# Experts block: triple-buffered staging of the expert weights in memory shared with the accumulators and one residual buffer

A Trainium2 kernel in raw Bass, reviewed for correctness before it was run.

## The reference

~~~python
import numpy as np
import jax
import jax.numpy as jnp
def _softmax(x, axis=-1):
    return jax.nn.softmax(x, axis=axis)
def _gelu(x):
    return jax.nn.gelu(x, approximate=True)
def _silu(x):
    return jax.nn.silu(x)
def _sigmoid(x):
    return jax.nn.sigmoid(x)
def _layernorm(x, axis=-1, eps=1e-05):
    m = jnp.mean(x, axis=axis, keepdims=True)
    v = jnp.var(x, axis=axis, keepdims=True)
    return (x - m) / jnp.sqrt(v + eps)
def _scatter_add(tgt, idx, src, axis=0):
    return tgt.at[idx].add(src)
def _segment_sum(src, seg, n):
    return jax.ops.segment_sum(src, seg, n)
kernel_name = 'mk_adaln_attn_ffn_d1_seqx_r2_4bba6c'
def setup_inputs(seed: int=0):
    np.random.seed(seed)
    _w = jnp.asarray
    def _rec_inputs():
        import jax
        import jax.numpy as jnp
        _rk = jax.random.key(seed)
        x = -0.0002928 + 1 * jax.random.normal(jax.random.fold_in(_rk, 1), (4, 1024, 512), jnp.float32)
        _lenS = 1024 - jax.random.randint(jax.random.fold_in(_rk, 7), (4,), 0, max(1, 1024 // 4) + 1, jnp.int32)
        _lenS2 = 1024 - jax.random.randint(jax.random.fold_in(_rk, 8), (4,), 0, max(1, 1024 // 4) + 1, jnp.int32)
        itok_Sx32_0_1023 = jax.random.randint(jax.random.fold_in(_rk, 12), (1024, 32), 0, 512, jnp.int32)
        condB_uprev = -0.456674 + 0.753242 * jax.random.normal(jax.random.fold_in(_rk, 14), (4,), jnp.float32)
        itok_B_0_8 = jax.random.randint(jax.random.fold_in(_rk, 15), (4,), 0, 9, jnp.int32)
        _validS = jnp.arange(1024)[None, :] < _lenS[:, None]
        _validS2 = jnp.arange(1024)[None, :] < _lenS2[:, None]
        _causal = jnp.tril(jnp.ones((1024, 1024), dtype=bool))
        mask_SxS_bk0 = jnp.logical_not(jnp.broadcast_to(_validS[0:1, :], (1024, 1024)))
        mask_Sx32_bk1 = jnp.ones((1024, 32), dtype=bool)
        return (x, itok_Sx32_0_1023, condB_uprev, itok_B_0_8, mask_SxS_bk0, mask_Sx32_bk1)
    x, itok_Sx32_0_1023, condB_uprev, itok_B_0_8, mask_SxS_bk0, mask_Sx32_bk1 = _rec_inputs()
    def _L0_cond_setup():
        import jax, jax.numpy as jnp
        import numpy as np
        B, S, D, H = (4, 512, 512, 16)
        DH = D // H
        K_SPARSE = 32
        LAMBDA_MAX, ALPHA = (10.0, 5.0)
        SPARSE_THRESHOLD = 1.0
        key = jax.random.key(seed)
        ks = jax.random.split(key, 12)
        x = jax.random.normal(ks[0], (B, S, D), dtype=jnp.float32)
        prior_mask = jax.random.bernoulli(ks[1], 0.1, (S, S))
        prior_indices = jax.random.randint(ks[2], (S, K_SPARSE), 0, S)
        prior_index_mask = jax.random.bernoulli(ks[3], 0.9, (S, K_SPARSE))
        prior_index_mask = prior_index_mask.at[:, 0].set(True)
        u_prev = jax.random.normal(ks[4], (B, 1), dtype=jnp.float32)
        sc = 1.0 / np.sqrt(D)
        Wq = jax.random.normal(ks[5], (D, D), dtype=jnp.float32) * sc
        Wk = jax.random.normal(ks[6], (D, D), dtype=jnp.float32) * sc
        Wv = jax.random.normal(ks[7], (D, D), dtype=jnp.float32) * sc
        Wo = jax.random.normal(ks[8], (D, D), dtype=jnp.float32) * sc
        bq = jnp.zeros((D,), jnp.float32)
        bk = jnp.zeros((D,), jnp.float32)
        bv = jnp.zeros((D,), jnp.float32)
        bo = jnp.zeros((D,), jnp.float32)
        return {'x': x, 'prior_mask': prior_mask, 'prior_indices': prior_indices, 'prior_index_mask': prior_index_mask, 'u_prev': u_prev, 'Wq': Wq, 'bq': bq, 'Wk': Wk, 'bk': bk, 'Wv': Wv, 'bv': bv, 'Wo': Wo, 'bo': bo}
    _L0_cond_all = _L0_cond_setup()
    _L0_cond_in = {k: v for k, v in _L0_cond_all.items() if k in ('Wq', 'bq', 'Wk', 'bk', 'Wv', 'bv', 'Wo', 'bo')}
    del _L0_cond_all
    def _L0_attn_setup():
        import jax, jax.numpy as jnp
        import numpy as np
        EMBED_DIM = 512
        NUM_HEADS = 16
        D_K = EMBED_DIM // NUM_HEADS
        MAX_LEN = 512
        BATCH = 4
        SEQ = 512
        key = jax.random.key(seed)
        ks = jax.random.split(key, 6)
        s = 1.0 / np.sqrt(EMBED_DIM)
        return {'x': jax.random.normal(ks[0], (BATCH, SEQ, EMBED_DIM), jnp.float32), 'Wq': jax.random.normal(ks[1], (EMBED_DIM, EMBED_DIM), jnp.float32) * s, 'bq': jnp.zeros((EMBED_DIM,), jnp.float32), 'Wk': jax.random.normal(ks[2], (EMBED_DIM, EMBED_DIM), jnp.float32) * s, 'bk': jnp.zeros((EMBED_DIM,), jnp.float32), 'Wv': jax.random.normal(ks[3], (EMBED_DIM, EMBED_DIM), jnp.float32) * s, 'bv': jnp.zeros((EMBED_DIM,), jnp.float32), 'Wo': jax.random.normal(ks[4], (EMBED_DIM, EMBED_DIM), jnp.float32) * s, 'bo': jnp.zeros((EMBED_DIM,), jnp.float32), 'rel_table': jax.random.normal(ks[5], (2 * MAX_LEN - 1, D_K), jnp.float32)}
    _L0_attn_all = _L0_attn_setup()
    _L0_attn_in = {k: v for k, v in _L0_attn_all.items() if k in ('Wq', 'bq', 'Wk', 'bk', 'Wv', 'bv', 'Wo', 'bo', 'rel_table')}
    del _L0_attn_all
    def _L0_cond2_setup():
        import jax, jax.numpy as jnp
        import numpy as np
        LN_EPS = 1e-05
        key = jax.random.key(seed)
        ks = jax.random.split(key, 8)
        B, S, H, A, L = (32, 1024, 512, 128, 10)
        return {'hidden_states': jax.random.normal(ks[0], (B, S, H), dtype=jnp.float32), 'language_ids': jax.random.randint(ks[1], (B,), 0, L, dtype=jnp.int64), 'W1': jax.random.normal(ks[2], (L, H, A), dtype=jnp.float32) * (1.0 / np.sqrt(H)), 'b1': jnp.zeros((L, A), dtype=jnp.float32), 'W2': jax.random.normal(ks[3], (L, A, H), dtype=jnp.float32) * (1.0 / np.sqrt(A)), 'b2': jnp.zeros((L, H), dtype=jnp.float32), 'gamma': jnp.ones((L, H), dtype=jnp.float32), 'beta': jnp.zeros((L, H), dtype=jnp.float32)}
    _L0_cond2_all = _L0_cond2_setup()
    _L0_cond2_in = {k: v for k, v in _L0_cond2_all.items() if k in ('W1', 'b1', 'W2', 'b2', 'gamma', 'beta')}
    del _L0_cond2_all
    def _L0_ffn_setup():
        import jax, jax.numpy as jnp
        import numpy as np
        D_MODEL = 512
        N_EXPERTS = 8
        TOP_K = 2
        B, S = (4, 1024)
        key = jax.random.key(seed)
        k_x, k_g, k_w = jax.random.split(key, 3)
        x = jax.random.normal(k_x, (B, S, D_MODEL), dtype=jnp.float32)
        gate_w = jax.random.normal(k_g, (N_EXPERTS, D_MODEL), dtype=jnp.float32) * (1.0 / np.sqrt(D_MODEL))
        bound = float(np.sqrt(6.0 / (D_MODEL + D_MODEL)))
        weight = jax.random.uniform(k_w, (N_EXPERTS, D_MODEL, D_MODEL), dtype=jnp.float32, minval=-bound, maxval=bound)
        return {'x': x, 'gate_w': gate_w, 'weight': weight}
    _L0_ffn_all = _L0_ffn_setup()
    _L0_ffn_in = {k: v for k, v in _L0_ffn_all.items() if k in ('gate_w', 'weight')}
    del _L0_ffn_all
    return {'x': x, 'itok_Sx32_0_1023': itok_Sx32_0_1023, 'condB_uprev': condB_uprev, 'itok_B_0_8': itok_B_0_8, 'mask_SxS_bk0': mask_SxS_bk0, 'mask_Sx32_bk1': mask_Sx32_bk1, 'L0_cond_Wq': _L0_cond_in['Wq'], 'L0_cond_bq': _L0_cond_in['bq'], 'L0_cond_Wk': _L0_cond_in['Wk'], 'L0_cond_bk': _L0_cond_in['bk'], 'L0_cond_Wv': _L0_cond_in['Wv'], 'L0_cond_bv': _L0_cond_in['bv'], 'L0_cond_Wo': _L0_cond_in['Wo'], 'L0_cond_bo': _L0_cond_in['bo'], 'L0_attn_Wq': _L0_attn_in['Wq'], 'L0_attn_bq': _L0_attn_in['bq'], 'L0_attn_Wk': _L0_attn_in['Wk'], 'L0_attn_bk': _L0_attn_in['bk'], 'L0_attn_Wv': _L0_attn_in['Wv'], 'L0_attn_bv': _L0_attn_in['bv'], 'L0_attn_Wo': _L0_attn_in['Wo'], 'L0_attn_bo': _L0_attn_in['bo'], 'L0_attn_rel_table': _L0_attn_in['rel_table'], 'L0_cond2_W1': _L0_cond2_in['W1'], 'L0_cond2_b1': _L0_cond2_in['b1'], 'L0_cond2_W2': _L0_cond2_in['W2'], 'L0_cond2_b2': _L0_cond2_in['b2'], 'L0_cond2_gamma': _L0_cond2_in['gamma'], 'L0_cond2_beta': _L0_cond2_in['beta'], 'L0_ffn_gate_w': _L0_ffn_in['gate_w'], 'L0_ffn_weight': _L0_ffn_in['weight']}
def reference(x, itok_Sx32_0_1023, condB_uprev, itok_B_0_8, mask_SxS_bk0, mask_Sx32_bk1, L0_cond_Wq, L0_cond_bq, L0_cond_Wk, L0_cond_bk, L0_cond_Wv, L0_cond_bv, L0_cond_Wo, L0_cond_bo, L0_attn_Wq, L0_attn_bq, L0_attn_Wk, L0_attn_bk, L0_attn_Wv, L0_attn_bv, L0_attn_Wo, L0_attn_bo, L0_attn_rel_table, L0_cond2_W1, L0_cond2_b1, L0_cond2_W2, L0_cond2_b2, L0_cond2_gamma, L0_cond2_beta, L0_ffn_gate_w, L0_ffn_weight):
    import jax
    import jax.numpy as jnp
    def _L0_cond_ref(x, prior_mask, prior_indices, prior_index_mask, u_prev, Wq, bq, Wk, bk, Wv, bv, Wo, bo):
        import jax, jax.numpy as jnp
        import numpy as np
        B, S, D, H = (4, 512, 512, 16)
        DH = D // H
        K_SPARSE = 32
        LAMBDA_MAX, ALPHA = (10.0, 5.0)
        SPARSE_THRESHOLD = 1.0
        Bb, Ss, Dd = x.shape
        scale = 1.0 / jnp.sqrt(jnp.asarray(DH, x.dtype))
        def proj(W, b):
            return (x @ W.T + b).reshape(Bb, Ss, H, DH).transpose(0, 2, 1, 3)
        Q, K, V = (proj(Wq, bq), proj(Wk, bk), proj(Wv, bv))
        lam = LAMBDA_MAX * jnp.exp(-ALPHA * u_prev.reshape(Bb))
        use_sparse = lam >= SPARSE_THRESHOLD
        scores = jnp.einsum('bhqd,bhkd->bhqk', Q, K) * scale
        prior_bias = jnp.where(prior_mask[:Ss, :Ss], 0.0, -1.0).astype(x.dtype)
        bias = lam[:, None, None, None] * prior_bias[None, None]
        dense_out = jnp.einsum('bhqk,bhkd->bhqd', jax.nn.softmax(scores + bias, axis=-1), V)
        idx = prior_indices[:Ss]
        Kg = K[:, :, idx]
        Vg = V[:, :, idx]
        s_scores = jnp.einsum('bhsd,bhskd->bhsk', Q, Kg) * scale
        s_scores = jnp.where(prior_index_mask[:Ss][None, None], s_scores, jnp.asarray(-jnp.inf, x.dtype))
        sparse_out = jnp.einsum('bhsk,bhskd->bhsd', jax.nn.softmax(s_scores, axis=-1), Vg)
        out = jnp.where(use_sparse[:, None, None, None], sparse_out, dense_out)
        out = out.transpose(0, 2, 1, 3).reshape(Bb, Ss, Dd)
        return out @ Wo.T + bo
    def _L0_attn_ref(x, Wq, bq, Wk, bk, Wv, bv, Wo, bo, rel_table):
        import jax, jax.numpy as jnp
        import numpy as np
        EMBED_DIM = 512
        NUM_HEADS = 16
        D_K = EMBED_DIM // NUM_HEADS
        MAX_LEN = 512
        BATCH = 4
        SEQ = 512
        b, n, e = x.shape
        h, d = (NUM_HEADS, D_K)
        def proj(W, bias):
            y = jnp.einsum('bne,fe->bnf', x, W) + bias
            return y.reshape(b, n, h, d).transpose(0, 2, 1, 3)
        Q = proj(Wq, bq)
        K = proj(Wk, bk)
        V = proj(Wv, bv)
        scores_content = jnp.einsum('bhid,bhjd->bhij', Q, K)
        pos = jnp.arange(n)
        rel_pos = jnp.clip(pos[:, None] - pos[None, :] + MAX_LEN - 1, 0, 2 * MAX_LEN - 2)
        rel_emb = rel_table[rel_pos]
        scores_pos = jnp.einsum('bhid,ijd->bhij', Q, rel_emb)
        scores = (scores_content + scores_pos) / np.sqrt(d).astype(np.float32)
        attn = jax.nn.softmax(scores, axis=-1)
        out = jnp.einsum('bhij,bhjd->bhid', attn, V)
        out = out.transpose(0, 2, 1, 3).reshape(b, n, e)
        return jnp.einsum('bne,fe->bnf', out, Wo) + bo
    def _L0_cond2_ref(hidden_states, language_ids, W1, b1, W2, b2, gamma, beta):
        import jax, jax.numpy as jnp
        import numpy as np
        LN_EPS = 1e-05
        w1 = W1[language_ids]
        w2 = W2[language_ids]
        h = jnp.einsum('bsh,bha->bsa', hidden_states, w1) + b1[language_ids][:, None, :]
        h = jax.nn.relu(h)
        adapted = jnp.einsum('bsa,bah->bsh', h, w2) + b2[language_ids][:, None, :]
        x = hidden_states + adapted
        mean = jnp.mean(x, axis=-1, keepdims=True)
        var = jnp.mean(jnp.square(x - mean), axis=-1, keepdims=True)
        normed = (x - mean) * jax.lax.rsqrt(var + LN_EPS)
        return normed * gamma[language_ids][:, None, :] + beta[language_ids][:, None, :]
    def _L0_ffn_ref(x, gate_w, weight):
        import jax, jax.numpy as jnp
        import numpy as np
        D_MODEL = 512
        N_EXPERTS = 8
        TOP_K = 2
        B, S = (4, 1024)
        logits = jnp.einsum('bsd,ed->bse', x, gate_w)
        topk_vals, topk_idx = jax.lax.top_k(logits, TOP_K)
        topk_weights = jax.nn.softmax(topk_vals, axis=-1)
        one_hot = jax.nn.one_hot(topk_idx, N_EXPERTS, dtype=x.dtype)
        weights_full = jnp.einsum('bsk,bske->bse', topk_weights, one_hot)
        expert_out = jnp.einsum('bsd,edh->bseh', x, weight)
        out = jnp.einsum('bse,bseh->bsh', weights_full, expert_out)
        return out
    x = x + _L0_attn_ref(_L0_cond_ref(x, mask_SxS_bk0, itok_Sx32_0_1023, mask_Sx32_bk1, condB_uprev[:, None], L0_cond_Wq, L0_cond_bq, L0_cond_Wk, L0_cond_bk, L0_cond_Wv, L0_cond_bv, L0_cond_Wo, L0_cond_bo), L0_attn_Wq, L0_attn_bq, L0_attn_Wk, L0_attn_bk, L0_attn_Wv, L0_attn_bv, L0_attn_Wo, L0_attn_bo, L0_attn_rel_table)
    x = x + _L0_ffn_ref(_L0_cond2_ref(x, itok_B_0_8, L0_cond2_W1, L0_cond2_b1, L0_cond2_W2, L0_cond2_b2, L0_cond2_gamma, L0_cond2_beta), L0_ffn_gate_w, L0_ffn_weight)
    return x
_drawn_inputs = setup_inputs
def setup_inputs(seed=0):
    import zlib
    import numpy as np
    out = dict(_drawn_inputs(seed))
    spreads = {'L0_cond_bq': (0.0, 0.1),
     'L0_cond_bk': (0.0, 0.8),
     'L0_cond_bv': (0.0, 0.1),
     'L0_cond_bo': (0.0, 0.1),
     'L0_attn_bq': (0.0, 0.8),
     'L0_attn_bk': (0.0, 0.8),
     'L0_attn_bv': (0.0, 0.1),
     'L0_attn_bo': (0.0, 0.1),
     'L0_cond2_b1': (0.0, 0.1),
     'L0_cond2_b2': (0.0, 0.1),
     'L0_cond2_gamma': (1.0, 0.2),
     'L0_cond2_beta': (0.0, 0.1)}
    factors = {'L0_attn_Wq': 2.894, 'L0_attn_Wk': 3.531, 'L0_attn_rel_table': 5.639}
    for name, (base, spread) in spreads.items():
        noise = np.random.default_rng([zlib.crc32(name.encode()), seed]).standard_normal(out[name].shape)
        drawn = base * np.exp(spread * noise) if base else spread * noise
        out[name] = jnp.asarray(drawn.astype(out[name].dtype))
    for name, factor in factors.items():
        out[name] = (out[name] * factor).astype(out[name].dtype)
    return out
~~~

## The kernel before

This version passed the check below.

Parts that the change does not touch are left out, as marked.

~~~python
from contextlib import ExitStack
import concourse.bass as bass
from concourse import mybir
F32 = mybir.dt.float32
F32R = mybir.dt.float32r
F16 = mybir.dt.float16
BF16 = mybir.dt.bfloat16
I32 = mybir.dt.int32
U8 = mybir.dt.uint8
U32 = mybir.dt.uint32
ALU = mybir.AluOpType
ACT = mybir.ActivationFunctionType
P = 128
B, S, D = 4, 1024, 512
H, DH = 16, 32
HG = P // DH
NG = H // HG
KT = D // P
CH = 512
NQ = S // P
NI = B * NG
SCALE = float(DH) ** -0.5
NSPARSE = 32
LAM_MAX, ALPHA, THRESHOLD = 10.0, 5.0, 1.0
MAXLEN = 512
NREL = 2 * MAXLEN - 1
RELW = 2 * S
UW = S + P
NE, TOPK = 8, 2
LANGS, AD = 10, 128
LN_EPS = 1e-5
MASKED = -1e30
ONE = 1
class Memory:
# ... lines 35 to 38 left out
    def sb(self, name, shape, dt=F32):
        return self.ctx.enter_context(self.nc.sbuf_tensor(f"{self.tag}_{name}", shape, dt))
    def ps(self, name, shape, dt=F32):
        return self.ctx.enter_context(self.nc.psum_tensor(f"{self.tag}_{name}", shape, dt))
    def sem(self, name):
        self.sems.append(self.nc.alloc_semaphore(f"{self.tag}_{name}"))
# ... lines 45 to 48 left out
def prior_block(nc, io, bias_d):
    NSAME = 8
    with ExitStack() as ctx:
# ... lines 52 to 83 left out
        with nc.Block() as block:
            @block.sync
            def _(sp):
                for dst, src in (
                    (iota1[:, :], io["iota1"]),
                    (named_i[:, :, :], io["prior_idx"].rearrange("(t p) j -> p t j", p=P)),
# ... lines 90 to 93 left out
                ):
                    sp.dma_start(dst, src).then_inc(loaded, 16)
                for t in range(NQ):
                    for b in range(B):
# ... lines 98 to 176 left out
def projection_block(nc, io, tag, source, weights, biases, out, q_d, k_d, v_d):
    wq_d, wk_d, wv_d = weights
    stages = (["o"] if out else []) + ["q", "k", "v"]
    with ExitStack() as ctx:
        m = Memory(nc, ctx, tag)
        w_in = [m.sb(f"w_in{i}", [P, KT, D]) for i in range(2)]
        w_hi = {n: m.sb(f"w{n}_hi", [P, KT, D], F32R) for n in stages}
        w_lo = {n: m.sb(f"w{n}_lo", [P, KT, D], F32R) for n in stages}
        cols = m.sb("cols", [P, 4, KT])
        x_in = [m.sb(f"x_in{s}", [P, KT, CH]) for s in range(2)]
# ... lines 187 to 190 left out
        NST = 4
# ... lines 192 to 194 left out
        NBANK = 4
        bank = [m.ps(f"bank{i}", [P, CH]) for i in range(NBANK)]
        w_loaded = [m.sem(f"w_loaded{i}") for i in range(2)]
        w_hi_done, w_lo_done, cols_loaded = m.sem("w_hi_done"), m.sem("w_lo_done"), m.sem("cols_loaded")
        x_loaded = [m.sem(f"x_loaded{s}") for s in range(2)]
        x_hi_done = m.sem("x_hi_done")
# ... lines 201 to 207 left out
        GT = len(body)
        exported = [g for g, (_, n, _) in enumerate(body) if n != "o"]
        with_hi = [g for g, (_, n, _) in enumerate(body) if n != "v"]
        NEX, NHI = len(exported), len(with_hi)
        w_d = {"o": out[0] if out else None, "q": wq_d, "k": wk_d, "v": wv_d}
        bias_col = {"o": 1, "q": 2, "k": 3}
        with nc.Block() as block:
# ... lines 215 to 224 left out
            def _(sp):
                for n, src in enumerate(biases):
                    sp.dma_start(cols[:, n, :], src).then_inc(cols_loaded, 16)
                for n, name in enumerate(stages):
                    sp.wait_ge(w_lo_done, max(0, n - 1))
                    sp.dma_start(w_in[n % 2][:, :, :], w_d[name].rearrange("(k p) n -> p k n", p=P))\
                        .then_inc(w_loaded[n % 2], 16)
                with sp.Fori(0, B) as b:
                    for e, g in enumerate(exported):
# ... lines 234 to 251 left out
            def _(act):
                for n, name in enumerate(stages):
                    act.wait_ge(w_loaded[n % 2], 16 * (n // 2 + 1))
                    act.activation(w_hi[name][:, :, :], w_in[n % 2][:, :, :], ACT.Identity)\
                        .then_inc(w_hi_done, 1)
                act.wait_ge(cols_loaded, 16 * len(biases))
                def split(b, s):
                    act.wait_ge(x_loaded[s], b * 16 + 16)
                    act.wait_ge(chunk_done[s], b + ONE)
                    for k in range(KT):
                        act.activation(x_hi[s][:, k, :], x_in[s][:, k, :], ACT.Identity,
                                       bias=cols[:, 0, k:k + 1]).then_inc(x_hi_done, 1)
                with act.Fori(0, B) as b:
                    split(b, 0)
                    for g, (s, name, j) in enumerate(body):
# ... lines 267 to 270 left out
                        if name != "o":
                            e = exported.index(g)
                            act.wait_ge(stored[e % NST], b * (32 * NEX // NST) + (32 * (e // NST) + ONE))
                            dst = st_hi[e % NST][:, :]
                        else:
                            dst = c_hi[:, j, :]
                        act.wait_ge(group_done, b * GT + (g + 1))
                        act.activation(dst, bank[g % NBANK][:, :], ACT.Identity,
                                       bias=cols[:, bias_col[name], j:j + 1]).then_inc(hi_done, 1)
            @block.vector
            def _(dve):
                for n, name in enumerate(stages):
                    dve.wait_ge(w_hi_done, n + 1)
                    dve.tensor_tensor(w_lo[name][:, :, :], w_in[n % 2][:, :, :],
                                      w_hi[name][:, :, :].bitcast(F32), ALU.subtract).then_inc(w_lo_done, 1)
                dve.wait_ge(cols_loaded, 16 * len(biases))
                dve.sem_inc(bank_free, NBANK)
                def split(b, s):
# ... lines 289 to 295 left out
                with dve.Fori(0, B) as b:
                    split(b, 0)
                    for g, (s, name, j) in enumerate(body):
                        if g == GT // 4:
                            split(b, 1)
                        src = bank[g % NBANK][:, :]
                        if name == "v":
                            e = exported.index(g)
                            dve.wait_ge(stored[e % NST], b * (32 * NEX // NST) + (32 * (e // NST) + ONE))
                            dve.wait_ge(group_done, b * GT + (g + 1))
                            dve.tensor_copy(st_v[e % NST][:, :], src).then_inc(bank_free, 1)
                            continue
                        if name == "o":
# ... lines 309 to 312 left out
                        dve.wait_ge(hi_done, b * NHI + (with_hi.index(g) + 1))
                        dve.scalar_tensor_tensor(out=lo, in0=src, scalar=cols[:, bias_col[name], j:j + 1],
                                                 in1=hi.bitcast(F32), op0=ALU.add, op1=ALU.subtract)\
                            .then_inc(bank_free, 1)
            @block.tensor
            def _(pe):
                pe.wait_ge(w_lo_done, len(stages))
                with pe.Fori(0, B) as b:
                    for g, (s, name, j) in enumerate(body):
                        if g % len(groups) == 0:
                            pe.wait_ge(x_lo_done[s], b + (1 + ONE))
                        if out and g % len(groups) == 4:
                            pe.wait_ge(bank_free, b * GT + (NBANK + g))
                        pe.wait_ge(bank_free, b * GT + (g + 1))
# ... lines 327 to 329 left out
                        for k in range(KT):
                            for wa, xa in ((w_hi, a_hi), (w_hi, a_lo), (w_lo, a_hi)):
                                if name == "v":
                                    lhs, rhs = xa[:, k, tile], wa[name][:, k, :]
# ... lines 334 to 336 left out
                                last = pe.matmul(bank[g % NBANK][:, :], lhs, rhs, start=first,
                                                 stop=(k == KT - 1 and wa is w_lo))
                        last.then_inc(group_done, 1)
                        if g % len(groups) == len(groups) - 1:
                            pe.drain().then_inc(chunk_done[s], 1)
def attention_block(nc, io, tag, q_d, k_d, v_d, o_d, bias_d=None, skew_d=None):
    rel = skew_d is not None
    NT = 2 * NQ
    NU = NT * HG
    NIT = NI // 2
    LAG = 2
    NRING = 3
    NP = 4
    NADD = 4 if rel else 2
    ULAG = 6
    RLAG = 2
    NUS = 4
    NSK = skew_d.shape[0] if rel else 0
# ... lines 355 to 369 left out
    STEPS = range(LAG, NU + LAG)
    early = [("U", w, c) for w in range(LAG + ULAG) for c in range(pieces(w)[0])] if rel else []
    turn = [item for step in STEPS for item in in_step(step)]
    RT = len(turn)
    at = {item: q for q, item in enumerate(early + turn)}
    def slot(item):
        return (at[item] - len(early)) % NRING
    def taker(item):
        kind, _, n = item
# ... lines 379 to 382 left out
    with ExitStack() as ctx:
# ... lines 384 to 422 left out
        NC = 5 if rel else 1
        from_one = slot_done + [added_done, o_done] + list(left.values()) + o_free + (u_stored if rel else [])
        with nc.Block() as block:
# ... lines 426 to 454 left out
            def _(sp):
# ... lines 456 to 532 left out
                for i in range(NADD):
                    sp.wait_ge(add_loaded[i], 16 * len(range(i, last_reads, NADD)))
            @block.scalar
            def _(act):
                act.wait_ge(consts, 16 * NC)
                if rel:
                    act.activation(r_hi, r_in, ACT.Identity).then_inc(r_hi_done, 1)
                def take(it, item):
                    act.wait_ge(ring_ready, it * RT + (at[item] + 1))
                    kind, n, c = item
                    src = bank[slot(item)]
                    if kind == "T":
                        dst, src = probT[parts(n)[3] % 2][:, parts(n)[2], 4 * c:4 * c + 4, :], src[:, :].rearrange("p (k n) -> p k n", k=4)
                    else:
                        width = pieces(n)[1]
                        dst, src = u_sb[n % NUS][:, c * width:(c + 1) * width], src[:, 0:width]
                    act.activation(dst, src, ACT.Copy).then_inc(left["act"], 1)
                def take_all(it, items):
                    for item in items:
# ... lines 552 to 582 left out
            def _(dve):
# ... lines 584 to 601 left out
                def third(it, w):
# ... lines 603 to 605 left out
                    dve.tensor_copy(u_sb[w % NUS][:, 2 * width:3 * width], bank[slot(("U", w, 2))][:, 0:width])\
                        .then_inc(left["dve"], 1)
                def scale_min(dst, lo, hi, add, first, least):
                    return dve.tensor_tensor_reduce(out=dst[:, lo:hi], in0=dst[:, lo:hi], in1=add, scale=-SCALE,
                                                    scalar=first, op0=ALU.add, op1=ALU.min, accum_out=least)
                NFAR = sum(band(u) != (0, S) for u in range(NU))
                def add_scale_min(it, u):
                    s, t, h, tt = parts(u)
                    lo, hi = band(u)
                    dst, least = scores[u % 2], negmax[:, u % 4:u % 4 + 1]
                    dve.wait_ge(scores_ready, it * NU + (u + 1))
                    dve.sem_inc(passed)
                    first = 3e38
                    if (lo, hi) != (0, S):
                        a, b = (0, lo) if lo else (hi, S)
                        first = far[:, u % 4:u % 4 + 1]
                        scale_min(dst, a, b, zeros[:, 0:b - a], 3e38, first).then_inc(far_done, 1)
                        fars = sum(band(n) != (0, S) for n in range(u + 1))
                        dve.wait_ge(far_done, it * NFAR + (fars + 1))
# ... lines 625 to 628 left out
                    dve.sem_inc(passed)
                    scale_min(dst, lo, hi, added[(u if rel else tt) % NADD][:, lo:hi], first, least)\
                        .then_inc(added_done, 1)
                for u in range(LAG):
# ... lines 633 to 735 left out
def adapter_block(nc, io, o_d, x1_d, y_d, gates_d):
    NCH = B * 2
# ... lines 738 to 745 left out
    with ExitStack() as ctx:
        m = Memory(nc, ctx, "ad")
        w_in = m.sb("w_in", [P, KT, D])
        wo_hi, wo_lo = m.sb("wo_hi", [P, KT, D], F32R), m.sb("wo_lo", [P, KT, D], F32R)
        g_in = m.sb("g_in", [P, KT, NE])
        g_hi, g_lo = m.sb("g_hi", [P, KT, NE], F32R), m.sb("g_lo", [P, KT, NE], F32R)
        cols = m.sb("cols", [P, 2, KT])
        ident = m.sb("ident", [P, P])
        iota8 = m.sb("iota8", [P, NE])
        ids = m.sb("ids", [1, B], I32)
        w1_in, w2_in = m.sb("w1_in", [P, KT, AD]), m.sb("w2_in", [P, D])
# ... lines 757 to 761 left out
        o_hi, o_lo = m.sb("o_hi", [P, KT, CH], F32R), m.sb("o_lo", [P, KT, CH], F32R)
        x1 = m.sb("x1", [P, KT, CH])
        x1_hi, x1_lo = m.sb("x1_hi", [P, KT, CH], F32R), m.sb("x1_lo", [P, KT, CH], F32R)
        h = m.sb("h", [P, CH])
# ... lines 766 to 773 left out
        y_hi, y_lo = m.sb("y_hi", [P, KT, CH], F32R), m.sb("y_lo", [P, KT, CH], F32R)
        lgT = m.sb("lgT", [NE, CH])
        lg = m.sb("lg", [P, 4, NE])
        top = m.sb("top", [P, 4, 8])
        top_i = m.sb("top_i", [P, 4, 8], U32)
        top_f = m.sb("top_f", [P, 4, 8])
        diff, e2 = m.sb("diff", [P, 4]), m.sb("e2", [P, 4])
        tot, wt = m.sb("tot", [P, 4]), m.sb("wt", [P, 2, 4])
        hot = m.sb("hot", [P, 4, NE])
        gates = m.sb("gates", [P, 4, NE])
        bank = [m.ps(f"bank{i}", [P, CH]) for i in range(8)]
        names = ("consts w_hi_done w_lo_done ad_loaded o_loaded xT_loaded o_hi_done o_lo_done adw_hi_done "
                 "adw_lo_done o_groups x1_done x1_hi_done x1_lo_done up_done h_done h_hi_done h_lo_done "
                 "down_done xx_done x1_turned x1n_done xx_turned rvar_ready root_ready yn_done y_turned yT_done y_hi_done y_lo_done "
# ... lines 788 to 792 left out
        NCONST = 7
# ... lines 794 to 796 left out
        with nc.Block() as block:
# ... lines 798 to 818 left out
            def _(sp):
                for dst, src in (
                    (ids[:, :], io["lang"]), (w_in[:, :, :], io["bWo"].rearrange("(k p) n -> p k n", p=P)),
                    (g_in[:, :, :], io["gateT"].rearrange("(k p) n -> p k n", p=P)),
                    (cols[:, 0, :], io["bbv"]), (cols[:, 1, :], io["bbo"]), (ident[:, :], io["ident"]),
                    (iota8[:, :], io["iota8"]),
                ):
                    sp.dma_start(dst, src).then_inc(sm["consts"], 16)
                sp.wait_ge(sm["consts"], 16 * NCONST)
                def language(chunk):
# ... lines 829 to 865 left out
            def _(act):
                ident_fn = ACT.Identity
                act.wait_ge(sm["consts"], 16 * NCONST)
                act.activation(wo_hi[:, :, :], w_in[:, :, :], ident_fn)
                act.activation(g_hi[:, :, :], g_in[:, :, :], ident_fn).then_inc(sm["w_hi_done"], 1)
                def split_o(chunk):
                    act.wait_ge(sm["o_loaded"], of(chunk, 16, 16))
# ... lines 873 to 876 left out
                def work(k, n):
# ... lines 878 to 880 left out
                    if n:
# ... lines 882 to 885 left out
                        for j in range(KT):
                            act.wait_ge(sm["x1_done"], of(n, 4, j + 1 + ONE))
                            act.activation(x1_hi[:, j, :], x1[:, j, :], ident_fn).then_inc(sm["x1_hi_done"], 1)
                    if k:
                        act.wait_ge(sm["gb_loaded"], of(k, 16, 16))
# ... lines 891 to 920 left out
            def _(dve):
                f32 = lambda t: t.bitcast(F32)
                dve.wait_ge(sm["w_hi_done"], 1)
                dve.tensor_tensor(wo_lo[:, :, :], w_in[:, :, :], f32(wo_hi[:, :, :]), ALU.subtract)
                dve.tensor_tensor(g_lo[:, :, :], g_in[:, :, :], f32(g_hi[:, :, :]), ALU.subtract)\
                    .then_inc(sm["w_lo_done"], 1)
                NCHAIN = 7 + 12
                def split_o(chunk):
# ... lines 929 to 959 left out
                def to_adapter(n):
# ... lines 961 to 965 left out
                    for j in range(KT):
                        dve.wait_ge(sm["o_groups"], of(n, 4, j + 1 + ONE))
                        dve.scalar_tensor_tensor(out=x1[:, j, :], in0=bank[4 + j][:, :],
                                                 scalar=cols[:, 1, j:j + 1], in1=xT[:, j, :],
                                                 op0=ALU.add, op1=ALU.add).then_inc(sm["x1_done"], 1)
                    for j in range(KT):
                        dve.wait_ge(sm["x1_hi_done"], of(n, 4, j + 1))
                        dve.tensor_tensor(x1_lo[:, j, :], x1[:, j, :], f32(x1_hi[:, j, :]), ALU.subtract)\
                            .then_inc(sm["x1_lo_done"], 1)
                def from_adapter(n):
# ... lines 976 to 978 left out
                    for j in range(KT):
                        dve.wait_ge(sm["down_done"], of(n, 4, j + 1 + ONE))
                        dve.scalar_tensor_tensor(out=xx[:, j, :], in0=bank[4 + j][:, :],
                                                 scalar=b_cols[:, 1 + j:2 + j], in1=x1[:, j, :],
                                                 op0=ALU.add, op1=ALU.add).then_inc(sm["xx_done"], 1)
                def split_y(k):
# ... lines 985 to 987 left out
                def choose(k):
                    dve.wait_ge(sm["logits_done"], of(k, 1, 1))
                    dve.tensor_copy(lgT[:, :], bank[3][0:NE, :]).then_inc(sm["lgT_done"], 1)
                    dve.wait_ge(sm["lg_turned"], of(k, 1, 1))
                    dve.tensor_copy(lg[:, :, :], bank[3][:, 0:4 * NE].rearrange("p (r e) -> p r e", r=4))\
                        .then_inc(sm["lg_done"], 1)
                    dve.wait_ge(sm["lg_done"], of(k, 1, 1 + ONE))
# ... lines 995 to 1003 left out
                    then(k, dve.tensor_copy(top_f[:, :, :], top_i[:, :, :]))
                    dve.wait_ge(sm["e2_ready"], of(k, 1, 1))
                    then(k, dve.tensor_scalar(tot[:, :], e2[:, :], 1.0, None, ALU.add))
                    then(k, dve.reciprocal(wt[:, 0, :], tot[:, :]))
                    then(k, dve.tensor_tensor(wt[:, 1, :], wt[:, 0, :], e2[:, :], ALU.mult))
                    dve.wait_ge(gates_stored, of(k, 16, ONE))
                    for r in range(4):
                        last = dve.tensor_scalar(hot[:, r, :], iota8[:, :], top_f[:, r, 1:2], wt[:, 1, r:r + 1],
                                                 ALU.is_equal, ALU.mult)
                    then(k, last)
                    for r in range(4):
                        last = dve.tensor_scalar(gates[:, r, :], iota8[:, :], top_f[:, r, 0:1],
                                                 wt[:, 0, r:r + 1], ALU.is_equal, ALU.mult)
                    then(k, last)
                    dve.tensor_tensor(gates[:, :, :], gates[:, :, :], hot[:, :, :], ALU.add)\
                        .then_inc(sm["gates_done"], 1)
                    for _ in range(NCHAIN - links[0]):
                        dve.sem_inc(sm["chain"], 1)
                def work(k, n):
                    links[0] = 0
                    if k:
                        normalise(k)
                    if n:
                        to_adapter(n)
                        from_adapter(n)
                    if k:
                        split_y(k)
                    if n:
                        split_o((n[0], n[1] + 1))
                    if k:
                        choose(k)
                split_o((0, 0))
                turns(dve, work)
            @block.tensor
            def _(pe):
                pe.wait_ge(sm["w_lo_done"], 1)
                def product(out, pairs):
                    n = len(pairs)
                    for i, (lhs, rhs) in enumerate(pairs):
                        last = pe.matmul(out, lhs, rhs, start=(i == 0), stop=(i == n - 1))
                    return last
                def turn(dst, src):
                    for k in range(KT):
                        last = pe.transpose(dst[:, k * P:(k + 1) * P], src(k), ident[:, :])
                    return last
                def tile(k):
                    return slice(k * P, (k + 1) * P)
                def part_two_starts(k):
                    pe.wait_ge(sm["xx_done"], of(k, 4, 4 + ONE))
                    for r in range(4):
                        if r == 3:
                            pe.wait_ge(sm["lg_done"], of(k, 1, ONE))
                        turn(bank[r], lambda j: xx[:, j, tile(r)]).then_inc(sm["xx_turned"], 1)
                def output_projection(n):
                    pe.wait_ge(sm["o_lo_done"], of(n, 1, 1 + ONE))
                    for j in range(KT):
                        product(bank[4 + j][:, :], [(w[:, i, tile(j)], a[:, i, :]) for i in range(KT)
                                                    for w, a in ((wo_hi, o_hi), (wo_hi, o_lo), (wo_lo, o_hi))])\
                            .then_inc(sm["o_groups"], 1)
                def turn_y(k):
                    for r in range(4):
                        pe.wait_ge(sm["yn_done"], of(k, 4, r + 1))
                        turn(bank[r], lambda j: yn[r][:, tile(j)]).then_inc(sm["y_turned"], 1)
                def adapter(n):
                    pe.wait_ge(sm["adw_lo_done"], of(n, 1, 1 + ONE))
                    pe.wait_ge(sm["x1_lo_done"], of(n, 4, 4))
                    product(bank[4][:, :], [(w[:, j, :], a[:, j, :]) for j in range(KT)
                                            for w, a in ((w1_hi, x1_hi), (w1_hi, x1_lo), (w1_lo, x1_hi))])\
                        .then_inc(sm["up_done"], 1)
                    for r in range(4):
                        if r == 3:
                            pe.wait_ge(sm["x1n_done"], of(n, 4, 1))
                        turn(bank[5 + r % 3], lambda j: x1[:, j, tile(r)]).then_inc(sm["x1_turned"], 1)
                    pe.wait_ge(sm["h_lo_done"], of(n, 1, 1))
                    pe.wait_ge(sm["x1n_done"], of(n, 4, 4))
                    for j in range(KT):
                        product(bank[4 + j][:, :], [(w[:, tile(j)], a[:, :])
                                                    for w, a in ((w2_hi, h_hi), (w2_hi, h_lo), (w2_lo, h_hi))])\
                            .then_inc(sm["down_done"], 1)
                def logits(k):
                    pe.wait_ge(sm["y_lo_done"], of(k, 1, 1))
                    product(bank[3][0:NE, :], [(w[:, j, :], a[:, j, :]) for j in range(KT)
                                               for w, a in ((g_hi, y_hi), (g_hi, y_lo), (g_lo, y_hi))])\
                        .then_inc(sm["logits_done"], 1)
                    pe.wait_ge(sm["lgT_done"], of(k, 1, 1))
                    pe.sem_inc(passed)
                    for r in range(4):
                        last = pe.transpose(bank[3][:, r * NE:(r + 1) * NE], lgT[:, tile(r)], ident[0:NE, 0:NE])
                    last.then_inc(sm["lg_turned"], 1)
                def work(k, n):
                    if k:
                        part_two_starts(k)
                    if n:
                        output_projection(n)
                    if k:
                        turn_y(k)
                    if n:
                        adapter(n)
                    if k:
                        logits(k)
                turns(pe, work)
def experts_block(nc, io, x1_d, y_d, gates_d, out_d):
    with ExitStack() as ctx:
        m = Memory(nc, ctx, "ex")
        w_hi = [m.sb(f"w_hi{e}", [P, KT, D], F32R) for e in range(NE)]
        w_lo = [m.sb(f"w_lo{e}", [P, KT, D], F32R) for e in range(NE)]
        w_in = m.sb("w_in", [P, KT, D])
        y = [[m.sb(f"y{s}_{a}", [P, KT, CH], F32R) for a in range(2)] for s in range(2)]
        x1 = [m.sb(f"x1_{s}", [P, 4, D]) for s in range(2)]
        gates = [m.sb(f"gates{s}", [P, 4, NE]) for s in range(2)]
        acc = [m.sb(f"acc{i}", [P, D]) for i in range(2)]
        out_sb = [m.sb(f"out_sb{i}", [P, D]) for i in range(2)]
        NBANK = 8
        bank = [m.ps(f"bank{i}", [P, D]) for i in range(NBANK)]
        w_loaded, w_hi_done, w_lo_done = m.sem("w_loaded"), m.sem("w_hi_done"), m.sem("w_lo_done")
        loaded = [m.sem(f"loaded{s}") for s in range(2)]
        group_done, added = m.sem("group_done"), m.sem("added")
        chunk_done = [m.sem(f"chunk_done{s}") for s in range(2)]
        summed = [m.sem(f"summed{s}") for s in range(2)]
        stored = [m.sem(f"stored{i}") for i in range(2)]
        passed = io["passed"]
        GC = 4 * NE
        GT = 2 * GC
        with nc.Block() as block:
            @block.gpsimd
            def _(pool):
                for sem in [added] + chunk_done + summed + stored:
                    pool.sem_inc(sem, ONE)
                with pool.Fori(0, B) as b:
                    for s in range(2):
                        pool.wait_ge(chunk_done[s], b + ONE)
                        pool.sem_inc(passed)
                        pool.wait_ge(summed[s], b + ONE)
                        pool.sem_inc(passed)
                        c = b * 2 + s
                        for a in range(2):
                            pool.dma_start(y[s][a][:, :, :].bitcast(F32), y_d[a, c, :, :, :]).then_inc(loaded[s], 16)
                        pool.dma_start(x1[s][:, :, :], x1_d[c, :, :, :]).then_inc(loaded[s], 16)
                        pool.dma_start(gates[s][:, :, :], gates_d[c, :, :, :]).then_inc(loaded[s], 16)
            @block.sync
            def _(sp):
                for e in range(NE):
                    sp.wait_ge(w_lo_done, e)
                    sp.dma_start(w_in[:, :, :], io["weight"][e, :, :].rearrange("(k p) n -> p k n", p=P))\
                        .then_inc(w_loaded, 16)
                with sp.Fori(0, B) as b:
                    for s in range(2):
                        for r in range(4):
                            sp.wait_ge(added, b * GT + (s * GC + (r + 1) * NE + ONE))
                            sp.sem_inc(passed)
                            sp.dma_start(out_d[b, s * CH + r * P:s * CH + (r + 1) * P, :], out_sb[r % 2][:, :])\
                                .then_inc(stored[r % 2], 16)
                for i in range(2):
                    sp.wait_ge(stored[i], 16 * 4 * B + ONE)
            @block.scalar
            def _(act):
                for e in range(NE):
                    act.wait_ge(w_loaded, 16 * (e + 1))
                    act.activation(w_hi[e][:, :, :], w_in[:, :, :], ACT.Identity).then_inc(w_hi_done, 1)
            @block.vector
            def _(dve):
                for e in range(NE):
                    dve.wait_ge(w_hi_done, e + 1)
                    dve.tensor_tensor(w_lo[e][:, :, :], w_in[:, :, :], w_hi[e][:, :, :].bitcast(F32),
                                      ALU.subtract).then_inc(w_lo_done, 1)
                with dve.Fori(0, B) as b:
                    for g in range(GT):
                        s, r, e = g // GC, g // NE % 4, g % NE
                        if g % GC == 0:
                            dve.wait_ge(loaded[s], b * 64 + 64)
                        if e == NE - 1:
                            dve.wait_ge(stored[r % 2], b * 64 + (16 * ((s * 4 + r) // 2) + ONE))
                        dve.wait_ge(added, b * GT + (g + ONE))
                        dve.wait_ge(group_done, b * GT + (g + 1))
                        src = x1[s][:, r, :] if e == 0 else acc[(e + 1) % 2][:, :]
                        dst = out_sb[r % 2][:, :] if e == NE - 1 else acc[e % 2][:, :]
                        dve.scalar_tensor_tensor(out=dst, in0=bank[g % NBANK][:, :], scalar=gates[s][:, r, e:e + 1],
                                                 in1=src, op0=ALU.mult, op1=ALU.add).then_inc(added, 1)
                        if g % GC == GC - 1:
                            dve.drain().then_inc(summed[s], 1)
            @block.tensor
            def _(pe):
                with pe.Fori(0, B) as b:
                    for g in range(GT):
                        s, r, e = g // GC, g // NE % 4, g % NE
                        if g % GC == 0:
                            pe.wait_ge(loaded[s], b * 64 + 64)
                        if r == 0 and s == 0:
                            pe.wait_ge(w_lo_done, e + 1)
                        if g >= NBANK:
                            pe.wait_ge(added, b * GT + (g - NBANK + 1 + ONE))
                        else:
                            pe.wait_ge(added, b * GT + ONE)
                        n = 0
                        for k in range(KT):
                            for a, w in ((0, w_hi), (0, w_lo), (1, w_hi)):
                                last = pe.matmul(bank[g % NBANK][:, :], y[s][a][:, k, r * P:(r + 1) * P],
                                                 w[e][:, k, :], start=(n == 0), stop=(n == 3 * KT - 1))
                                n += 1
                        last.then_inc(group_done, 1)
                        if g % GC == GC - 1:
                            pe.drain().then_inc(chunk_done[s], 1)
def build_program(nc, io, out_d):
    def scratch(name, shape):
        return nc.dram_tensor(name, shape, F32, kind="Internal").ap()
    q_d, k_d = scratch("q_parts", (2, NI, P, S)), scratch("k_parts", (2, NI, P, S))
    v_d = scratch("values", (NI, S, P))
    q2_d, k2_d = scratch("q2_parts", (2, NI, P, S)), scratch("k2_parts", (2, NI, P, S))
    v2_d = scratch("values2", (NI, S, P))
    bias_d = scratch("prior_bias", (B, S, S))
    o_d, o2_d = scratch("attended", (NI, P, S)), scratch("attended2", (NI, P, S))
    skew_d = scratch("position_scores", (8, P * UW))
    x1_d = scratch("x1", (B * 2, P, 4, D))
    y_d = scratch("normed", (2, B * 2, P, KT, CH))
    gates_d = scratch("gates", (B * 2, P, 4, NE))
    io["passed"] = nc.alloc_semaphore("passed")
    prior_block(nc, io, bias_d)
    projection_block(
        nc, io, "pa",
        lambda b, s: io["xT"][:, bass.ds(b * S + s * CH, CH)].rearrange("(k p) n -> p k n", p=P),
        (io["aWq"], io["aWk"], io["aWv"]), (io["zero_cols"], io["zero_cols"], io["abq"], io["abk"]),
        None, q_d, k_d, v_d)
    attention_block(nc, io, "aa", q_d, k_d, v_d, o_d, bias_d=bias_d)
    projection_block(
        nc, io, "pb",
        lambda b, s: o_d[bass.ds(b * NG, NG), :, s * CH:(s + 1) * CH].rearrange("k p n -> p k n"),
        (io["bWq"], io["bWk"], io["bWv"]), (io["abv"], io["abo"], io["bbq"], io["bbk"]),
        (io["aWo"],), q2_d, k2_d, v2_d)
    attention_block(nc, io, "ab", q2_d, k2_d, v2_d, o2_d, skew_d=skew_d)
    adapter_block(nc, io, o2_d, x1_d, y_d, gates_d)
    experts_block(nc, io, x1_d, y_d, gates_d, out_d)
def _layout(inputs):
    import numpy as np
    a = {k: np.asarray(v) for k, v in inputs.items()}
    def cols(v):
        return v.reshape(-1, P).T
    x = a["x"].reshape(B * S, D)
    out = {"xT": x.T}
    for short, name in (("a", "L0_cond_"), ("b", "L0_attn_")):
        for n in "qkvo":
            out[f"{short}W{n}"] = a[f"{name}W{n}"].T
            out[f"{short}b{n}"] = cols(a[f"{name}b{n}"])
    w = np.arange(RELW)
    out["relT"] = a["L0_attn_rel_table"][np.clip(NREL - 1 - (w - MAXLEN), 0, NREL - 1)].T
    out["zero_cols"] = np.zeros((P, KT), np.float32)
    out["ident"] = np.eye(P, dtype=np.float32)
    out["iota1"] = np.broadcast_to(np.arange(1, S + 1, dtype=np.float32), (P, S))
    out["iota8"] = np.broadcast_to(np.arange(NE, dtype=np.float32), (P, NE))
    out["prior_idx"] = a["itok_Sx32_0_1023"]
    out["prior_valid"] = a["mask_Sx32_bk1"].view(np.uint8)
    out["prior_mask"] = a["mask_SxS_bk0"].view(np.int32)
    out["uprev"] = np.broadcast_to(a["condB_uprev"].reshape(1, B), (P, B))
    out["lang"] = a["itok_B_0_8"].reshape(1, B)
    out["W1"], out["W2"] = a["L0_cond2_W1"], a["L0_cond2_W2"]
    by_p = [a["L0_cond2_b1"].reshape(LANGS, 1, P)]
    by_p += [a[f"L0_cond2_{n}"].reshape(LANGS, KT, P) for n in ("b2", "gamma", "beta")]
    out["adcols"] = np.concatenate(by_p, axis=1).transpose(0, 2, 1)
    out["gateT"] = a["L0_ffn_gate_w"].T
    out["weight"] = a["L0_ffn_weight"]
    return {k: np.ascontiguousarray(v) for k, v in out.items()}
def kernel(**inputs):
    import concourse.bacc as _bacc
    from concourse.bass_utils import run_bass_kernel_spmd as _run
    nc = _bacc.Bacc("TRN2", target_bir_lowering=False, num_devices=1)
    arrays, io = {}, {}
    for name, a in _layout(inputs).items():
        arrays[f"in_{name}"] = a
        io[name] = nc.dram_tensor(f"in_{name}", a.shape, mybir.dt.from_np(a.dtype), kind="ExternalInput").ap()
    out_d = nc.dram_tensor("out_0", (B, S, D), F32, kind="ExternalOutput").ap()
    build_program(nc, io, out_d)
    r = _run(nc, [arrays], core_ids=[0])
    return r.results[0]["out_0"]
~~~

## The change

The change lets the eight expert weight matrices stream in with up to three loads in flight, where one staging buffer used to serialise load, rounding and residual subtraction. SBUF is nearly full, so the two extra staging buffers are memory that is idle during weight preparation: the accumulator and output tiles, merged into one `sums` tensor, and the second residual buffer `x1[1]`. Each staging buffer gets its own load semaphore. The Pool queue holds back the first load of the second half-chunk until all weights have been split.

~~~diff
--- before.py
+++ after.py
@@ -1110,13 +1110,16 @@
         w_in = m.sb("w_in", [P, KT, D])
         y = [[m.sb(f"y{s}_{a}", [P, KT, CH], F32R) for a in range(2)] for s in range(2)]
         x1 = [m.sb(f"x1_{s}", [P, 4, D]) for s in range(2)]
         gates = [m.sb(f"gates{s}", [P, 4, NE]) for s in range(2)]
-        acc = [m.sb(f"acc{i}", [P, D]) for i in range(2)]
-        out_sb = [m.sb(f"out_sb{i}", [P, D]) for i in range(2)]
+        sums = m.sb("sums", [P, 4, D])
+        acc, out_sb = [sums[:, i, :] for i in range(2)], [sums[:, 2 + i, :] for i in range(2)]
+        w_ins = [w_in[:, :, :], sums[:, :, :], x1[1][:, :, :]]
+        NW = len(w_ins)
         NBANK = 8
         bank = [m.ps(f"bank{i}", [P, D]) for i in range(NBANK)]
-        w_loaded, w_hi_done, w_lo_done = m.sem("w_loaded"), m.sem("w_hi_done"), m.sem("w_lo_done")
+        w_loaded = [m.sem(f"w_loaded{i}") for i in range(NW)]
+        w_hi_done, w_lo_done = m.sem("w_hi_done"), m.sem("w_lo_done")
         loaded = [m.sem(f"loaded{s}") for s in range(2)]
         group_done, added = m.sem("group_done"), m.sem("added")
         chunk_done = [m.sem(f"chunk_done{s}") for s in range(2)]
         summed = [m.sem(f"summed{s}") for s in range(2)]
@@ -1134,38 +1137,41 @@
                         pool.wait_ge(chunk_done[s], b + ONE)
                         pool.sem_inc(passed)
                         pool.wait_ge(summed[s], b + ONE)
                         pool.sem_inc(passed)
+                        if s == 1:
+                            pool.wait_ge(w_lo_done, NE)
                         c = b * 2 + s
                         for a in range(2):
                             pool.dma_start(y[s][a][:, :, :].bitcast(F32), y_d[a, c, :, :, :]).then_inc(loaded[s], 16)
                         pool.dma_start(x1[s][:, :, :], x1_d[c, :, :, :]).then_inc(loaded[s], 16)
                         pool.dma_start(gates[s][:, :, :], gates_d[c, :, :, :]).then_inc(loaded[s], 16)
             @block.sync
             def _(sp):
                 for e in range(NE):
-                    sp.wait_ge(w_lo_done, e)
-                    sp.dma_start(w_in[:, :, :], io["weight"][e, :, :].rearrange("(k p) n -> p k n", p=P))\
-                        .then_inc(w_loaded, 16)
+                    if e >= NW:
+                        sp.wait_ge(w_lo_done, e - NW + 1)
+                    sp.dma_start(w_ins[e % NW], io["weight"][e, :, :].rearrange("(k p) n -> p k n", p=P))\
+                        .then_inc(w_loaded[e % NW], 16)
                 with sp.Fori(0, B) as b:
                     for s in range(2):
                         for r in range(4):
                             sp.wait_ge(added, b * GT + (s * GC + (r + 1) * NE + ONE))
                             sp.sem_inc(passed)
-                            sp.dma_start(out_d[b, s * CH + r * P:s * CH + (r + 1) * P, :], out_sb[r % 2][:, :])\
+                            sp.dma_start(out_d[b, s * CH + r * P:s * CH + (r + 1) * P, :], out_sb[r % 2])\
                                 .then_inc(stored[r % 2], 16)
                 for i in range(2):
                     sp.wait_ge(stored[i], 16 * 4 * B + ONE)
             @block.scalar
             def _(act):
                 for e in range(NE):
-                    act.wait_ge(w_loaded, 16 * (e + 1))
-                    act.activation(w_hi[e][:, :, :], w_in[:, :, :], ACT.Identity).then_inc(w_hi_done, 1)
+                    act.wait_ge(w_loaded[e % NW], 16 * (e // NW + 1))
+                    act.activation(w_hi[e][:, :, :], w_ins[e % NW], ACT.Identity).then_inc(w_hi_done, 1)
             @block.vector
             def _(dve):
                 for e in range(NE):
                     dve.wait_ge(w_hi_done, e + 1)
-                    dve.tensor_tensor(w_lo[e][:, :, :], w_in[:, :, :], w_hi[e][:, :, :].bitcast(F32),
+                    dve.tensor_tensor(w_lo[e][:, :, :], w_ins[e % NW], w_hi[e][:, :, :].bitcast(F32),
                                       ALU.subtract).then_inc(w_lo_done, 1)
                 with dve.Fori(0, B) as b:
                     for g in range(GT):
                         s, r, e = g // GC, g // NE % 4, g % NE
@@ -1174,10 +1180,10 @@
                         if e == NE - 1:
                             dve.wait_ge(stored[r % 2], b * 64 + (16 * ((s * 4 + r) // 2) + ONE))
                         dve.wait_ge(added, b * GT + (g + ONE))
                         dve.wait_ge(group_done, b * GT + (g + 1))
-                        src = x1[s][:, r, :] if e == 0 else acc[(e + 1) % 2][:, :]
-                        dst = out_sb[r % 2][:, :] if e == NE - 1 else acc[e % 2][:, :]
+                        src = x1[s][:, r, :] if e == 0 else acc[(e + 1) % 2]
+                        dst = out_sb[r % 2] if e == NE - 1 else acc[e % 2]
                         dve.scalar_tensor_tensor(out=dst, in0=bank[g % NBANK][:, :], scalar=gates[s][:, r, e:e + 1],
                                                  in1=src, op0=ALU.mult, op1=ALU.add).then_inc(added, 1)
                         if g % GC == GC - 1:
                             dve.drain().then_inc(summed[s], 1)
~~~

## The check

The check is the build for the chip, then a run in the instruction-level simulator with its race detector on. The run must end, and the outputs must be finite and agree with the reference within bounds. The ways it can end:

A. it passes
B. a data race: two accesses to the same memory (SBUF, PSUM or DRAM) that nothing orders, a PSUM bank conflict among them
C. a semaphore race: a wait that different increments can meet, or an increment or clear that is not ordered with a wait and can change what the wait sees
D. deadlock or hang: instructions wait on each other for ever, whether the build finds the cycle, the simulator stops, or the run times out
E. NaN or inf turns up in an output or on the way
F. wrong values: finite, but they differ from the reference by more than the check allows
G. a read of memory that was never written or still holds another tile's data, or an access out of bounds
H. the build refuses the kernel: no space, an operand or instruction that the hardware rules do not allow, or a check of the builder such as low-precision accumulation
I. the chip stops the program with an error

## The review, before the run

**Staging rotation.** Experts 0, 3, 6 use `w_in`, experts 1, 4, 7 use `sums`, and experts 2, 5 use `x1[1]`. All three are [128, 4, 512] fp32, so shapes agree.
- SP reloads a buffer after `sp.wait_ge(w_lo_done, e - NW + 1)`, which is e−2. That is the completion of expert e−3, the buffer's previous user.
- DVE's subtraction for e−3 waited on `w_hi_done`, so ACT's read of the buffer is covered too. Safe.

**Load semaphores.** `act.wait_ge(w_loaded[e % NW], 16 * (e // NW + 1))` expects 16, 32, 48 on buffers 0 and 1, and 16, 32 on buffer 2.
- The second load on a semaphore is issued only after the first was consumed. Partial increments of two DMAs therefore cannot mix.
- The first three loads have separate semaphores. Safe.

**`x1[1]`, weights against residual.** Pool's first s=1 load could overwrite the weights of expert 2 or 5. `pool.wait_ge(w_lo_done, NE)` requires all eight subtractions, which transitively covers the weight DMAs and both engines' reads.
- The count stays at 8, so later trips pass at once.
- In later trips `summed[1]` orders the last DVE reads of `x1[1]`, as before.

**Deadlock.** Weight preparation needs only SP, ACT and DVE, and none of them waits for the s=1 Pool load.
- The s=0 load is issued without the new wait, so `loaded[0]` reaches 64.
- PE starts group 0 at `w_lo_done` ≥ 1. DVE reaches its loop after its eighth subtraction. No cycle.

**`sums`, weights against accumulators.** This place deserves the least trust. Expert 7 is staged in `sums`, and DVE's last prologue instruction reads all of it. DVE's group 0 then writes `acc[0]`, which is `sums[:, 0, :]`.
- The waits before that write are `loaded[0]`, `added` ≥ 1 (Pool's initial increment) and `group_done` ≥ 1. PE's group 0 needed only `w_lo_done` ≥ 1, so no semaphore ties this write to the read of expert 7.
- Group 1's write of `acc[1]` waits on group 0.
- At group 7, which writes `out_sb[0]`, PE has waited for `w_lo_done` ≥ 8, so that write is ordered.
- What remains is a write after a read on one engine, protected only by DVE's in-order queue. The Trainium skill's page on VectorE perf modes documents stale data for same-engine read-after-write. It says the compiler's back end lets same-engine ordered edges skip the semaphore.
- The old code already relies on in-order completion within an engine: `wo_hi` is published by the increment on `g_hi`. It shows no bare same-engine write after read that would settle the detector's view.
- The values are safe, because the subtraction consumes its input before the next instruction writes. If the detector demands a semaphore here, this fails as a data race.
- ACT's read of expert 7 and the DMA that filled it are ordered by `w_hi_done` ≥ 8.

**Accumulation loop.** `acc` and `out_sb` are disjoint 512-column slices of `sums`. The `added` chain orders the ping-pong, and `stored[r % 2]` still protects output slices from DVE overwrites. Counts over 4 × 64 groups are unchanged.

**PSUM.** Bank rotation over eight banks and the `added` waits in PE are untouched.

**Space and build.** `sums` replaces four 2 KiB-per-partition tensors with one of 8 KiB, so SBUF use is equal. Two more semaphores are allocated. Indexed tensors are already access patterns, and the dropped `[:, :]` suffixes match that. The new immediate-valued wait directly before a dynamic-address DMA is a small build risk.

**Numerics and initialisation.** The arithmetic is the same, every staging byte is loaded before it is read, and each row sum's first accumulator write takes `x1` as its addend.

Chances: A 0.57, B 0.33, C 0.02, D 0.02, E 0.01, F 0.02, G 0.01, H 0.02, I 0.00.

Forecast: A

## The result

The version failed with a data race.

~~~text
RaceCondition: Single-core race (core 0)
WRITE(ex_sums) without proper synchronization with prior op READ(ex_sums) which is DVE instruction #5886, but this WRITE is only synchronized with DVE instructions through #5883.
Prior Instruction I-15805 : DVE TensorTensor wait:S[ex_w_hi_done]>=8 out=[dt.float32r@ex_w_lo7_set:[[2048, 128], [1, 2048]]] in=[dt.float32@ex_sums_set:[[2048, 128], [1, 2048]], dt.float32@ex_w_hi7_set:[[2048, 128], [1, 2048]]] op=AluOpType.subtract  update:S[ex_w_lo_done]++1
Current Instruction I-15820 : DVE TensorScalarPtr wait:S[ex_group_done]>=R[DVE_tmp_15816] out=[dt.float32@ex_sums_set:[[2048, 128], [1, 512]]] in=[dt.float32@ex_bank0_set:[[512, 128], [1, 512]], dt.float32@ex_gates0_set:[[32, 128], [1, 1]], dt.float32@ex_x1_0_set:[[2048, 128], [1, 512]]] op0=AluOpType.mult reverse0=False op1=AluOpType.add reverse1=False apply_transpose=False is_tensor_scalar_addr=False is_scalar_tensor_tensor=True is_tensor_tensor_scan=False negate_second_output=False  update:S[ex_added]++1
~~~

## The repair

A later version passed the same check. Against the failing version:

~~~diff
--- before.py
+++ after.py
@@ -1166,18 +1166,19 @@
                 for e in range(NE):
                     act.wait_ge(w_loaded[e % NW], 16 * (e // NW + 1))
                     act.activation(w_hi[e][:, :, :], w_ins[e % NW], ACT.Identity).then_inc(w_hi_done, 1)
             @block.vector
             def _(dve):
                 for e in range(NE):
                     dve.wait_ge(w_hi_done, e + 1)
                     dve.tensor_tensor(w_lo[e][:, :, :], w_ins[e % NW], w_hi[e][:, :, :].bitcast(F32),
                                       ALU.subtract).then_inc(w_lo_done, 1)
+                dve.wait_ge(w_lo_done, NE)
                 with dve.Fori(0, B) as b:
                     for g in range(GT):
                         s, r, e = g // GC, g // NE % 4, g % NE
                         if g % GC == 0:
                             dve.wait_ge(loaded[s], b * 64 + 64)
                         if e == NE - 1:
                             dve.wait_ge(stored[r % 2], b * 64 + (16 * ((s * 4 + r) // 2) + ONE))
                         dve.wait_ge(added, b * GT + (g + ONE))
                         dve.wait_ge(group_done, b * GT + (g + 1))
~~~

## Why

**The fault.** `sums` is both the staging buffer of experts 1, 4 and 7 and the home of the accumulators:

- `w_ins = [w_in[:, :, :], sums[:, :, :], x1[1][:, :, :]]`
- `acc, out_sb = [sums[:, i, :] for i in range(2)], ...`

DVE's last prologue instruction, the subtraction for expert 7, reads all of `sums`. DVE's group 0 then writes `acc[0]`, which is `sums[:, 0, :]`. No semaphore that group 0 waits on carries the completion of that subtraction.

**Which instructions the message names.** The prior one waits `S[ex_w_hi_done]>=8`, writes `ex_w_lo7` and reads 2048 columns of `ex_sums`. It is expert 7's subtraction.

The current one reads `ex_bank0`, `ex_gates0` and `ex_x1_0`, so s = 0 and e = 0. That leaves g = 0, 8, 16 or 24. From g = 8 on, PE has already passed `pe.wait_ge(w_lo_done, e + 1)` with e = 7. The wait on `group_done` would therefore carry all eight subtractions, and the same holds for every later trip. Only g = 0 of the first trip fits.

**What group 0 does wait for.**
- `loaded[0]` comes from Pool's s = 0 loads. Pool's new `pool.wait_ge(w_lo_done, NE)` stands only under `if s == 1`, so it is not behind these loads.
- `added` ≥ 1 is met by Pool's starting increment.
- `group_done` ≥ 1 comes from PE, which needed `w_lo_done` ≥ 1, so it carries expert 0 only.

**Where #5883 comes from.** DVE knows more than expert 0 through its own earlier wait `w_hi_done` ≥ 8. ACT's rounding of expert 7 waited for its load. SP issued that load after `sp.wait_ge(w_lo_done, e - NW + 1)`, with e = 7 and NW = 3, so at 5. Five increments cover experts 0 to 4. Expert 4's subtraction stands three before expert 7's, and 5886 − 3 = 5883. This takes the numbering as one per subtraction, which the message suggests (the wait is folded into the instruction) but does not state.

The checker therefore does not count DVE program order as ordering a write after a read. Groups 1 to 6, which also write `acc` slices, get no edge to expert 7 through PE either. Each of them does wait on `added` for the group before it, and group 0 stands behind the subtraction in DVE's queue. The message counts DVE instructions "through" a number, and the passing kernel publishes `wo_lo` by the increment on the later `g_lo`, so the checker most likely takes groups 1 to 6 as ordered by group 0's completion. Group 7 is ordered through PE as well. The message names one conflict, at group 0.

Before the change, `acc` and `out_sb` were tensors of their own, so no prologue read touched them.

**The repair.** It is one line, `dve.wait_ge(w_lo_done, NE)`, between the prologue and the loop.
- Only DVE's eight subtractions increment `w_lo_done`, by 1 each on completion. A value of 8 can only mean that expert 7's read has finished.
- Every later DVE write to `sums` stands behind this wait, so groups 0 to 6 are covered together.
- It cannot deadlock, because all eight increments come from instructions earlier in the same queue.

This is a real ordering edge and not a change of what the checker sees. The repair contains no other change.

**Not settled.** No run shows whether the failing version would have computed wrong values. The simulator raised the race, and the output comparison was not reported.

## On a chip

Nothing shown settles whether it does harm on a chip. The Trainium skill's page on VectorE perf modes measures stale data only for an unsynchronised same-engine read after write, while this is a write after read; the write covers columns 0–511 of `sums`, which the code's 2048-column read takes first if it runs in ascending order, so damage looks unlikely, but that is inference.

## The review in hindsight

The review named the exact cause: group 0's write of `acc[0]` after expert 7's read of `sums`, with "no semaphore" tying the two. It gave B 0.33 and still chose A.

"It shows no bare same-engine write after read that would settle the detector's view" is true of the code as printed. The step that went wrong is that the review then favoured DVE's in-order queue, although no passing code relied on it for such a pair. The same loop held a hint the other way, though not proof. `dve.wait_ge(added, b * GT + (g + ONE))` makes DVE wait for its own previous group every time. Mostly that covers a read after a write, but at `e == 0` the group reads `x1` and overwrites the `acc[0]` that the previous group read, and the wait stands there too. `choose` also has DVE wait on `lg_done`, which DVE itself increments, but directly after DVE wrote `lg`, so that wait speaks for a read after a write.

The `wo_hi` example shows only that a later increment publishes earlier work to another engine. It does not show that a following write on the same engine waits for an earlier read. "The values are safe, because the subtraction consumes its input before the next instruction writes" was stated without naming support, and no run tested it.

The clearing of `x1[1]`, the load counts and group 7 was right.

## What to carry to other kernels

When separate buffers are merged or lent to an earlier phase, list for each byte range the last reader of the old use and the first writer of the new use, also when both sit on the same engine. This race detector does not accept program order between two DVE compute instructions as ordering a write after a read; a wait on the reader's own completion semaphore satisfied it. A guard added for one shared buffer, such as Pool's wait for `x1[1]`, says nothing about the other shared buffer. To see what a wait really covers, follow each semaphore back to the count it required.
